# Separate staging buffer for the last block's routed rows, and a new issue schedule for the late GpSimd scatters of a fused attention and mixture-of-experts kernel

A Trainium2 kernel in raw Bass, reviewed for correctness before it was run.

## The reference

~~~python
import numpy as np
import jax
import jax.numpy as jnp
def _softmax(x, axis=-1):
    return jax.nn.softmax(x, axis=axis)
def _gelu(x):
    return jax.nn.gelu(x, approximate=True)
def _silu(x):
    return jax.nn.silu(x)
def _sigmoid(x):
    return jax.nn.sigmoid(x)
def _layernorm(x, axis=-1, eps=1e-05):
    m = jnp.mean(x, axis=axis, keepdims=True)
    v = jnp.var(x, axis=axis, keepdims=True)
    return (x - m) / jnp.sqrt(v + eps)
def _scatter_add(tgt, idx, src, axis=0):
    return tgt.at[idx].add(src)
def _segment_sum(src, seg, n):
    return jax.ops.segment_sum(src, seg, n)
kernel_name = 'mk_sandwich_d1_jaxref_r8_185eba'
def setup_inputs(seed: int=0):
    np.random.seed(seed)
    _w = jnp.asarray
    def _L0_attn_setup():
        import jax, jax.numpy as jnp
        import numpy as np
        import math
        EMBED = 128
        HEADS = 16
        HEAD_DIM = EMBED // HEADS
        HIDDEN = 512
        NUM_BUCKETS = 32
        MAX_DISTANCE = 128
        LN_EPS = 1e-06
        KQ_EPS = 1e-06
        def _rms_norm(xs, weight):
            xf = xs.astype(jnp.float32)
            var = jnp.mean(jnp.square(xf), axis=-1, keepdims=True)
            ys = xs * jax.lax.rsqrt(var + LN_EPS) * weight
            return ys.astype(xs.dtype)
        def _normalize_kq(kq):
            ss = jnp.sum(jnp.square(kq), axis=-1, keepdims=True)
            return kq * jax.lax.rsqrt(ss + KQ_EPS)
        def _rel_position_bucket(rp):
            rp = -jnp.minimum(rp, 0)
            max_exact = NUM_BUCKETS // 2
            is_small = rp < max_exact
            safe = jnp.maximum(rp, 1).astype(jnp.float32)
            large = max_exact + (jnp.log(safe / max_exact) / math.log(MAX_DISTANCE / max_exact) * (NUM_BUCKETS - max_exact)).astype(jnp.int32)
            large = jnp.minimum(large, NUM_BUCKETS - 1)
            return jnp.where(is_small, rp, large)
        key = jax.random.key(seed)
        ks = jax.random.split(key, 8)
        B, S = (2, 256)
        w = 0.02
        return {'x': jax.random.normal(ks[0], (B, S, EMBED), dtype=jnp.float32), 'ln1_w': jnp.ones((EMBED,), jnp.float32), 'Wq': jax.random.normal(ks[1], (EMBED, EMBED), jnp.float32) * w, 'Wk': jax.random.normal(ks[2], (EMBED, EMBED), jnp.float32) * w, 'Wv': jax.random.normal(ks[3], (EMBED, EMBED), jnp.float32) * w, 'rel_bias': jax.random.normal(ks[4], (NUM_BUCKETS, HEADS), jnp.float32) * w, 'scale': jnp.ones((HEADS,), jnp.float32), 'Wo': jax.random.normal(ks[5], (EMBED, EMBED), jnp.float32) * w, 'ln2_w': jnp.ones((EMBED,), jnp.float32), 'W1': jax.random.normal(ks[6], (EMBED, HIDDEN), jnp.float32) * w, 'W2': jax.random.normal(ks[7], (HIDDEN, EMBED), jnp.float32) * w}
    _L0_attn_in = _L0_attn_setup()
    def _L0_ffn_setup():
        import jax, jax.numpy as jnp
        import numpy as np
        H = 128
        I = 352
        E = 8
        TOP_K = 2
        def _moe(hidden_states, router_w, gate_w, up_w, down_w):
            B, S, Hd = hidden_states.shape
            x = hidden_states.reshape(-1, Hd)
            logits = x @ router_w.T
            probs = jax.nn.softmax(logits.astype(jnp.float32), axis=-1)
            top_w, top_idx = jax.lax.top_k(probs, TOP_K)
            top_w = top_w.astype(x.dtype)
            onehot = jax.nn.one_hot(top_idx, E, dtype=x.dtype)
            w_te = jnp.einsum('tk,tke->te', top_w, onehot)
            g = jnp.einsum('th,eih->tei', x, gate_w)
            u = jnp.einsum('th,eih->tei', x, up_w)
            h = jax.nn.silu(g) * u
            y = jnp.einsum('tei,ehi,te->th', h, down_w, w_te)
            return y.reshape(B, S, Hd)
        key = jax.random.key(seed)
        ks = jax.random.split(key, 5)
        s = 0.02
        return {'hidden_states': jax.random.normal(ks[0], (2, 128, H), dtype=jnp.float32), 'router_w': jax.random.normal(ks[1], (E, H), dtype=jnp.float32) * s, 'gate_w': jax.random.normal(ks[2], (E, I, H), dtype=jnp.float32) * s, 'up_w': jax.random.normal(ks[3], (E, I, H), dtype=jnp.float32) * s, 'down_w': jax.random.normal(ks[4], (E, H, I), dtype=jnp.float32) * s}
    _L0_ffn_in = _L0_ffn_setup()
    _d = {'L0_attn_x': _L0_attn_in['x'], 'L0_attn_ln1_w': _L0_attn_in['ln1_w'], 'L0_attn_Wq': _L0_attn_in['Wq'], 'L0_attn_Wk': _L0_attn_in['Wk'], 'L0_attn_Wv': _L0_attn_in['Wv'], 'L0_attn_rel_bias': _L0_attn_in['rel_bias'], 'L0_attn_scale': _L0_attn_in['scale'], 'L0_attn_Wo': _L0_attn_in['Wo'], 'L0_attn_ln2_w': _L0_attn_in['ln2_w'], 'L0_attn_W1': _L0_attn_in['W1'], 'L0_attn_W2': _L0_attn_in['W2'], 'L0_ffn_router_w': _L0_ffn_in['router_w'], 'L0_ffn_gate_w': _L0_ffn_in['gate_w'], 'L0_ffn_up_w': _L0_ffn_in['up_w'], 'L0_ffn_down_w': _L0_ffn_in['down_w']}
    _x0 = _d['L0_attn_x']
    _d['L0_attn_x'] = jax.random.normal(jax.random.fold_in(jax.random.key(seed), 1), (8, 512, 128), dtype=_x0.dtype)
    del _x0
    return _d
def reference(L0_attn_x, L0_attn_ln1_w, L0_attn_Wq, L0_attn_Wk, L0_attn_Wv, L0_attn_rel_bias, L0_attn_scale, L0_attn_Wo, L0_attn_ln2_w, L0_attn_W1, L0_attn_W2, L0_ffn_router_w, L0_ffn_gate_w, L0_ffn_up_w, L0_ffn_down_w):
    def _L0_attn_ref(x, ln1_w, Wq, Wk, Wv, rel_bias, scale, Wo, ln2_w, W1, W2):
        import jax, jax.numpy as jnp
        import numpy as np
        import math
        EMBED = 128
        HEADS = 16
        HEAD_DIM = EMBED // HEADS
        HIDDEN = 512
        NUM_BUCKETS = 32
        MAX_DISTANCE = 128
        LN_EPS = 1e-06
        KQ_EPS = 1e-06
        def _rms_norm(xs, weight):
            xf = xs.astype(jnp.float32)
            var = jnp.mean(jnp.square(xf), axis=-1, keepdims=True)
            ys = xs * jax.lax.rsqrt(var + LN_EPS) * weight
            return ys.astype(xs.dtype)
        def _normalize_kq(kq):
            ss = jnp.sum(jnp.square(kq), axis=-1, keepdims=True)
            return kq * jax.lax.rsqrt(ss + KQ_EPS)
        def _rel_position_bucket(rp):
            rp = -jnp.minimum(rp, 0)
            max_exact = NUM_BUCKETS // 2
            is_small = rp < max_exact
            safe = jnp.maximum(rp, 1).astype(jnp.float32)
            large = max_exact + (jnp.log(safe / max_exact) / math.log(MAX_DISTANCE / max_exact) * (NUM_BUCKETS - max_exact)).astype(jnp.int32)
            large = jnp.minimum(large, NUM_BUCKETS - 1)
            return jnp.where(is_small, rp, large)
        B, S, E = x.shape
        xn = _rms_norm(x, ln1_w)
        q = (xn @ Wq).reshape(B, S, HEADS, HEAD_DIM)
        k = (xn @ Wk).reshape(B, S, HEADS, HEAD_DIM)
        v = (xn @ Wv).reshape(B, S, HEADS, HEAD_DIM)
        q = _normalize_kq(q)
        k = _normalize_kq(k)
        pos = jnp.arange(S, dtype=jnp.int32)
        bucket = _rel_position_bucket(pos[None, :] - pos[:, None])
        bias = rel_bias[bucket]
        bias = jnp.transpose(bias, (2, 0, 1))[None]
        attn = jnp.einsum('bqhd,bkhd->bhqk', q, k) + bias
        attn = attn * scale[None, :, None, None]
        causal = pos[None, :] - pos[:, None] < 0
        attn = jnp.where(causal[None, None], attn, -1000000.0)
        attn = jax.nn.softmax(attn, axis=-1)
        y = jnp.einsum('bhqk,bkhd->bqhd', attn, v).reshape(B, S, E)
        y = y @ Wo + x
        z = _rms_norm(y, ln2_w)
        z = jax.nn.relu(z @ W1) @ W2
        return z + y
    def _L0_ffn_ref(hidden_states, router_w, gate_w, up_w, down_w):
        import jax, jax.numpy as jnp
        import numpy as np
        H = 128
        I = 352
        E = 8
        TOP_K = 2
        def _moe(hidden_states, router_w, gate_w, up_w, down_w):
            B, S, Hd = hidden_states.shape
            x = hidden_states.reshape(-1, Hd)
            logits = x @ router_w.T
            probs = jax.nn.softmax(logits.astype(jnp.float32), axis=-1)
            top_w, top_idx = jax.lax.top_k(probs, TOP_K)
            top_w = top_w.astype(x.dtype)
            onehot = jax.nn.one_hot(top_idx, E, dtype=x.dtype)
            w_te = jnp.einsum('tk,tke->te', top_w, onehot)
            g = jnp.einsum('th,eih->tei', x, gate_w)
            u = jnp.einsum('th,eih->tei', x, up_w)
            h = jax.nn.silu(g) * u
            y = jnp.einsum('tei,ehi,te->th', h, down_w, w_te)
            return y.reshape(B, S, Hd)
        return _moe(hidden_states, router_w, gate_w, up_w, down_w)
    x = L0_attn_x
    x = x + _layernorm(_L0_attn_ref(_layernorm(x, axis=-1), L0_attn_ln1_w, L0_attn_Wq, L0_attn_Wk, L0_attn_Wv, L0_attn_rel_bias, L0_attn_scale, L0_attn_Wo, L0_attn_ln2_w, L0_attn_W1, L0_attn_W2), axis=-1)
    x = x + _layernorm(_L0_ffn_ref(_layernorm(x, axis=-1), L0_ffn_router_w, L0_ffn_gate_w, L0_ffn_up_w, L0_ffn_down_w), axis=-1)
    return x
_drawn_inputs = setup_inputs
def setup_inputs(seed=0):
    import zlib
    import numpy as np
    out = dict(_drawn_inputs(seed))
    spreads = {'L0_attn_ln1_w': (1.0, 0.6), 'L0_attn_scale': (1.0, 0.6), 'L0_attn_ln2_w': (1.0, 0.6)}
    factors = {'L0_attn_Wq': 8.0,
     'L0_attn_Wk': 7.478,
     'L0_attn_Wv': 4.744,
     'L0_attn_rel_bias': 8.0,
     'L0_attn_Wo': 4.157}
    for name, (base, spread) in spreads.items():
        noise = np.random.default_rng([zlib.crc32(name.encode()), seed]).standard_normal(out[name].shape)
        drawn = base * np.exp(spread * noise) if base else spread * noise
        out[name] = jnp.asarray(drawn.astype(out[name].dtype))
    for name, factor in factors.items():
        out[name] = (out[name] * factor).astype(out[name].dtype)
    return out
~~~

## The kernel before

This version passed the check below.

Parts that the change does not touch are left out, as marked.

~~~python
from contextlib import ExitStack
import numpy as np
import concourse.bass as bass
from concourse import mybir
ALU = mybir.AluOpType
ACT = mybir.ActivationFunctionType
AX = mybir.AxisListType.X
F32 = mybir.dt.float32
BF16 = mybir.dt.bfloat16
I32 = mybir.dt.int32
P = 128
NEG = -1.0e30
RING = 16
INNER = 8
ROWS = 72
UNITS = 5
GROUPS = 4
NU = UNITS * GROUPS
LN_EPS = 1e-5
RMS_EPS = 1e-6
KQ_EPS = 1e-6
RSQRT_SEED = float(0x5F3759DF)
PE_AT = (dict(val=1, turn0=4, turn1=8, xt=-5, qk0=-4, qk1=-2, rx=3, logits=4, vsum=1, o0=3, o1=3, yt=5, wo=6, zt=7, h0=8, h1=9, h2=10, h3=10, ffn_a=12, ffn=13, count=6, peel00=5, peel01=6, peel10=9, peel11=10),
    dict(rx=0, logits=1, vsum=0, count=3, o0=1, o1=2, yt=3, wo=5, zt=6, h0=7, h1=7, h2=7, h3=7, ffn_a=8, ffn=8))
ACT_AT = (dict(val=2, seed=1, xt=-6, qk0=-5, qk1=-2, out0=12, out1=1, rx=2, rexp=6, yt=4, ysq=12, zt=7, h0=8, h1=9, h2=10, h3=10, xb2=3, part0=4, half0=4, last0=6, part1=8, half1=9, last1=10, xar=-7, xa=1),
    dict(out1=0, rx=0, xb2=2, rexp=3, yt=4, zt=6, ysq=6, h0=6, h1=6, h2=7, h3=7, xa=3))
DVE_AT = (dict(norm0=-3, norm1=1, norm2=1, lg=2, top2=3, top2b=3, vsum=0, o0=1, o1=1, wo=4, ffn=13, astat=13, place=5, place2=6, tab0=6, tab1=6, tab2=9, ln=16, xstat=16, xb=19),
    dict(lg=1, top2=1, top2b=2, vsum=0, place=3, place2=3, tab0=4, tab1=17, tab2=21, o0=1, o1=2, wo=5, ffn=8, astat=9, ln=12, xstat=13, xb=15))
POOL_AT = (dict(far=9, yroot=11, aroot=14, xroot=19, sc0=5, sc1=10, sc2=13, sc3=17, sc4=22, sc5=24, sc6=27, sc7=29),
    dict(yroot=6, aroot=9, xroot=13, sc0=3, sc1=4, sc2=4, sc3=5, sc4=5, sc5=6, sc6=7, sc7=8))
WEIGHTS_AT = (14, 3)
FIRST = 24
EARLY = 40
TABLE_AT = (0, 1, 2, 3, 6, 7)
PADS_AT = 32
STEPS = 16
M1_USES = ("rx", "logits", "vsum", "o0", "o1", "yt", "wo", "zt", "h0", "h1", "h2", "h3", "ffn", "count")
ROUTE_USES = ("rx", "logits", "count")
# ... lines 39 to 45 left out
def block_kernel(nc, x_d, ln1_d, wq_d, wk_d, wv_d, rel_d, scale_d, wo_d, ln2_d, w1_d, w2_d,
                 router_d, gate_d, up_d, down_d, out_d):
    NB, S, D = x_d.shape
    BUCKETS, H = rel_d.shape
    DH = D // H
    HID = w1_d.shape[1]
    E, I, _ = gate_d.shape
    T = S // P
    NT = NB * T
    NTOK = NB * S
    HC = HID // P
    IC = [(c * P, min(P, I - c * P)) for c in range((I + P - 1) // P)]
    REGION = NTOK + P
    DUMMY = E * REGION
    STILES = (2 * NTOK + E * (P - 1)) // P
    ROW = D + 2
    WEXP = 2 * I + len(IC) * P
    starts = bucket_starts(BUCKETS, 128)
    assert (S, D, DH, T, H) == (512, P, 8, 4, 16)
    UNUSED = STILES - 2 * NTOK // P
    LAST_ROW = DUMMY + (UNUSED - 1) * P
    assert UNUSED <= E
    slots_d = nc.dram_tensor("slots", [E * REGION + E * P, ROW], F32)
    pads_d = nc.dram_tensor("pads", [E * P, ROW], F32)
    ytok_d = nc.dram_tensor("ytok", [2 * NTOK + 2 * E * P, D], F32)
    parts_d = nc.dram_tensor("parts", [2, 2, 3, P, S], BF16)
    toe_d = nc.dram_tensor("toe", [H, 3 * P], F32)
    TW = 2 * P + 3 * P // 4
    assert starts[-1] <= P
    with ExitStack() as ctx:
        def sb(name, shape, dt=F32):
            return ctx.enter_context(nc.sbuf_tensor(name, shape, dt))
        def sem(name):
            return ctx.enter_context(nc.semaphore(name))
        X = sb("X", [P, NT, D])
        XA = sb("XA", [P, T, D])
        WALL0 = 22528
        arena = sb("arena", [P, WALL0 + E * WEXP])
        KS = arena[:, 0:4096].bitcast(BF16).rearrange("p (h t) -> p h t", h=H)
        QS = arena[:, 4096:8192].bitcast(BF16).rearrange("p (h t) -> p h t", h=H)
        TAB = arena[:, 8192:14336].rearrange("p (h c) -> p h c", h=H)
        V2 = [arena[:, at:at + 2048].rearrange("p (t c) -> p t c", t=T) for at in (WALL0, 14336)]
        V2F = [arena[:, at:at + 1024].rearrange("p (t c) -> p t c", t=2) for at in (WALL0 + 2048, 16384)]
        EB = [arena[:, 17408 + 1024 * u:17408 + 1024 * (u + 1)] for u in range(UNITS)]
        PP = arena[:, WALL0 + 3072:WALL0 + 4608].bitcast(BF16).rearrange("p (m c s) -> p m c s", m=2, c=3)
        QK = arena[:, WALL0 + 4608:WALL0 + 5632].rearrange("p (t c) -> p t c", t=T)
        SQ = arena[:, WALL0 + 5632:WALL0 + 6656].rearrange("p (t c) -> p t c", t=T)
        XAR = arena[:, WALL0 + 6656:WALL0 + 7168].rearrange("p (t c) -> p t c", t=T)
        XART = arena[:, WALL0 + 7168:WALL0 + 7680]
        WALL = arena[:, WALL0:WALL0 + E * WEXP]
        assert E * WEXP >= 7680
        WQKV = sb("WQKV", [P, 3 * D])
        WO = sb("WO", [P, D])
        W1 = sb("W1", [P, HID])
        W2 = sb("W2", [P, HC, D])
        RT = sb("RT", [P, E])
        LNW = sb("LNW", [P, 2])
        SCB = sb("SCB", [P, H])
        IDN = sb("IDN", [P, P])
        NIB = sb("NIB", [P, P], BF16)
        TRI = sb("TRI", [P, P])
        ONES = sb("ONES", [P, P])
        ST = sb("ST", [P, NT, 6])
        MV = sb("MV", [P, NT, 2])
        RSR = sb("RSR", [P, 2, NT])
        NM0 = sb("NM0", [P, 2, NT])
        NWA = sb("NWA", [P, P])
        NWB = sb("NWB", [P, P])
        NWC = sb("NWC", [P, P])
        XSUM = sb("XSUM", [P, NB])
        SS = sb("SS", [P, T * 2 * H])
        RSQ = sb("RSQ", [P, T * 2 * H])
        OS = sb("OS", [P, 2, S])
        RD = sb("RD", [P, T, H])
        YN = sb("YN", [P, T, D])
        YT = sb("YT", [P, S])
        Y = sb("Y", [P, T, D])
        VROW = sb("VROW", [1, D])
        ZT = sb("ZT", [P, S])
        H1T = sb("H1T", [P, HC, S])
        A = sb("A", [P, T, D])
        STP = sb("STP", [P, 2, T, 6])
        MVP = sb("MVP", [P, 2, T, 2])
        SSY = sb("SSY", [P, T])
        RZ = sb("RZ", [P, 4, T])
        NM = sb("NM", [P, 2, T])
        MH = sb("MH", [P, 2 * T])
        IDLE = sb("IDLE", [P, P])
        FEPS = sb("FEPS", [P, 1])
        FNW = sb("FNW", [P, 2, 2 * T])
        XBA = sb("XBA", [P, 2, T, 2, ROW])
        XB = [XBA[:, r] for r in range(2)]
        XBT = sb("XBT", [P, S])
        R = 2 * T
        LG = sb("LG", [P, R, E])
        LG2 = sb("LG2", [P, R, E])
        OH = sb("OH", [P, 2, R, E])
        EQ = sb("EQ", [P, R, E])
        REV = sb("REV", [P, R, E])
        MX = sb("MX", [P, 4, R])
        EX = sb("EX", [P, R, E + 1])
        MM = sb("MM", [P, R, E])
        TB = sb("TB", [P, E])
        POS = sb("POS", [P, R, E])
        PSEL = sb("PSEL", [P, 2, R, E])
        POSF = sb("POSF", [P, 2, R])
        IDX = [sb(f"IDX{r}", [P, 2, R], I32) for r in range(2)]
        PADI = sb("PADI", [P, E], I32)
        EROW = sb("EROW", [P, E])
        AE = sb("AE", [P, E + 1])
        NTE = sb("NTE", [P, E], I32)
        NTF = sb("NTF", [P, 4, E])
        SIO = sb("SIO", [P, STILES])
        SRF = sb("SRF", [P, 2, STILES])
        SRI = sb("SRI", [P, 2, STILES], I32)
        yw, ynw = (a[:, :, :].rearrange("p a b -> p (a b)") for a in (Y, YN))
        BR, CMR, RB = yw[0:H, 0:3 * P], yw[0:H, 3 * P:4 * P], ynw[0:H, 0:BUCKETS]
        CMW = yw[:, 3 * P:4 * P]
        GM, SCP = ynw[0:H, P:P + 1], ynw[0:H, P + 1:P + 2]
        h1w = H1T[:, :, :].rearrange("p a b -> p (a b)")
        TOE = h1w[:, 0:4 * TW].rearrange("p (h x) -> p h x", h=4)
        FLIP = h1w[:, 4 * TW:4 * TW + P]
        CF = sb("CF", [P, H])
        WRAW = OS[:, :, :].rearrange("p a b -> p (a b)")[:, 0:3 * D]
        W1R = OS[:, :, :].rearrange("p a b -> p (a b)")[:, 3 * D:3 * D + HID]
        SCM = sb("SCM", [P, 2, max(FIRST, EARLY - FIRST, STILES - EARLY), E])
        XGA = sb("XGA", [P, INNER * ROW])
        YSA = sb("YSA", [P, INNER * D])
        XGB = arena[:, 8192:8192 + (RING - INNER) * ROW]
        YSB = arena[:, 8192 + (RING - INNER) * ROW:8192 + (RING - INNER) * (ROW + D)]
        XG = [a[:, ROW * r:ROW * (r + 1)] for a, n in ((XGA, INNER), (XGB, RING - INNER)) for r in range(n)]
        YS = [a[:, D * r:D * (r + 1)] for a, n in ((YSA, INNER), (YSB, RING - INNER)) for r in range(n)]
        WSX = sb("WSX", [P, 3 * 512])
        WST = [a[:, 512 * k:512 * (k + 1)] for a, n in ((YSA, 2), (XGA, 2), (WSX, 3)) for k in range(n)]
        NST = len(WST)
        PADV = [a[:, 0:E * ROW].rearrange("p (e c) -> p e c", c=ROW) for a in (XGA, WSX)]
        NIC = len(IC)
        CHUNKS = [(P, 0, P * (NIC - 1)), (IC[-1][1], P * (NIC - 1), P * NIC)]
        WSEL = [arena[:, 2 * I * r:2 * I * (r + 1)] for r in range(4)]
        MOE0 = 4 * 2 * I
        XGT = [arena[:, MOE0 + P * r:MOE0 + P * (r + 1)] for r in range(2)]
        SGB = [arena[:, MOE0 + 2 * P + NIC * P * r:MOE0 + 2 * P + NIC * P * (r + 1)] for r in range(2)]
        HTB = [arena[:, MOE0 + 2 * P + NIC * P * (2 + r):MOE0 + 2 * P + NIC * P * (3 + r)] for r in range(2)]
        assert MOE0 + 2 * P + 4 * NIC * P <= 8192
        SC = ctx.enter_context(nc.psum_tensor("SC", [P, 2, 1024], F32))
        OA = ctx.enter_context(nc.psum_tensor("OA", [P, 512], F32))
        M0 = ctx.enter_context(nc.psum_tensor("M0", [P, 512], F32))
        M1S = [ctx.enter_context(nc.psum_tensor(f"M1{r}", [P, 512], F32)) for r in range(2)]
        x_in = [sem(f"x_in{i}") for i in range(4)]
        w_in = sem("w_in")
        rel_in = sem("rel_in")
# ... lines 197 to 275 left out
        HX = NT // 4
        HG = H // GROUPS
        USES0 = 6
        TABS = H * 3 * P // 512
        TAB_BANKS = [SC[:, k // 2, 512 * (k % 2):512 * (k % 2 + 1)] for k in range(4)] + [M1S[k % 2][:, :] for k in range(TABS - 4)]
        TABF = arena[:, 8192:8192 + H * 3 * P]
# ... lines 282 to 308 left out
        FY = [arena[:, 1024 * r:1024 * (r + 1)].rearrange("p (k t d) -> p k t d", k=2, t=T) for r in range(NB)]
        SUMS = [SC[:, 0, 0:512], SC[:, 0, 512:1024], SC[:, 1, 0:512], SC[:, 1, 512:1024], M0[:, :], OA[:, :], M1S[0][:, :], M1S[1][:, :]]
        BY_POOL, BY_TENSOR = (0, 1, 2, 3, 5), (4, 6, 7)
        ROOT_POOL, ROOT_VECTOR = (1, 2), (0, 3)
        NORM_SCALAR, NORM_VECTOR = (1, 0, 3, 2, 5, 6), (7, 4)
        OUT_POOL, OUT_VECTOR = (1, 3, 2, 5), (0, 7, 4, 6)
# ... lines 315 to 317 left out
        def rooted(eng, b):
            if b // 2 in ROOT_POOL:
                eng.wait_ge(f_rstd, ROOT_POOL.index(b // 2) + 1)
            else:
                eng.wait_ge(f_dve_rstd, ROOT_VECTOR.index(b // 2) + 1)
        NBLK = E * I // P
        HIGH = NBLK - 8
# ... lines 325 to 328 left out
        NHI = len(lots)
# ... lines 330 to 332 left out
        NWT = len(lots)
# ... lines 334 to 344 left out
        def copy_lot(copy, i):
# ... lines 346 to 352 left out
            for k, c0, n, at in todo:
                ins = copy(WALL[0:k, at:at + n], M0[0:k, c0:c0 + n])
            ins.then_inc(wt_free, 1)
        def mul_first(eng, g, u):
            e = EB[u].rearrange("p (j c) -> p j c", j=2)
# ... lines 358 to 367 left out
        def store(sp, b):
            if b in OUT_POOL:
                sp.wait_ge(f_out[1], OUT_POOL.index(b) + 1)
            else:
                sp.wait_ge(f_out[0], OUT_VECTOR.index(b) + 1)
            sp.dma_start(out_v[:, T * b:T * (b + 1), :], X[:, T * b:T * (b + 1), :]).then_inc(out_done[b % 2], 16)
        def takes(b, g):
# ... lines 375 to 377 left out
            return 16 * b + 4 * g + more, 12 * b + 3 * g - more
        def lots_at(b, n):
            u = NU * b + n
            first, second = NU * (NB - 2) + WEIGHTS_AT[0], NU * (NB - 1) + WEIGHTS_AT[1]
            i = u - first if u < first + NHI else u - second + NHI if u >= second else -1
            return [i] if 0 <= i < NWT else []
        def early_tile(b, n):
            return [n + STEPS * (b - NB)] if b >= NB else []
        def positions(b):
            return range(NU if b < NB else STEPS if b == NB else EARLY - STEPS)
        def weights_offset(eng, s):
            return eng.value_load(SRI[0:1, 1, s:s + 1], min_val=0, max_val=(E - 1) * WEXP)
        @block.sync
        def _(sp):
# ... lines 392 to 426 left out
            def stack(b):
# ... lines 428 to 447 left out
                for half in range(2):
# ... lines 449 to 451 left out
                    if b > 0:
                        sp.wait_ge(qk_done, NU * (b - 1) + NU // 2 * (half + 1))
                    if b == 0 and half == 0:
                        rows(0, HG, kq_first)
# ... lines 456 to 477 left out
            for r in range(2):
                sp.wait_ge(scattered[r], 16 * (NT - 4 * T))
            for s in range(EARLY):
                if s == FIRST:
                    sp.wait_ge(table_rdy, 2)
                    for r in range(2):
                        sp.wait_ge(scattered[r], 16 * (NT - 2 * T))
                load(s, s % RING, s // RING)
                if s == PADS_AT:
# ... lines 487 to 492 left out
            for r in range(2):
                sp.wait_ge(scattered[r], 16 * NT)
            sp.wait_ge(pad_out, 16 * E)
            for s in range(EARLY, STILES):
# ... lines 497 to 507 left out
        def _(pe):
# ... lines 509 to 545 left out
            def far_bias():
                pe.wait_ge(bias_rows, 1)
                pe.matmul(OA[:, 0:H], BR[:, 3 * P - 1:3 * P].broadcast_to([H, P]), IDN[0:H, 0:H], start=True, stop=True).then_inc(cf_full, 1)
            def table_max(k):
                first = True
# ... lines 551 to 574 left out
            def scores(b, n):
# ... lines 576 to 578 left out
                if NU * b + n >= 2:
                    pe.wait_ge(exp_done, NU * b + n - 1)
                if b == 0 and n == 0:
                    pe.wait_ge(kq_first, 16 * 6)
# ... lines 583 to 640 left out
            def on_m1(body, k):
# ... lines 642 to 656 left out
                elif k == "wo":
# ... lines 658 to 660 left out
                    for t in range(T):
                        mm = pe.matmul(M1[:, P * t:P * (t + 1)], YT[:, P * t:P * (t + 1)], WO[:, :], start=True, stop=True)
                elif k == "zt":
                    pe.wait_ge(*drained(body, "wo"))
                    mm = turn4(M1, Y)
                elif k in ("h0", "h1", "h2", "h3"):
                    c = int(k[1])
                    pe.wait_ge(*drained(body, "zt"))
                    if b == 0 and c == 0:
                        pe.wait_ge(wq_rdy, 2)
                    mm = pe.matmul(M1[:, :], W1[:, P * c:P * (c + 1)], ZT[:, :], start=True, stop=True)
                elif k == "ffn":
                    mm = ffn(body, range(T // 2, T))
                elif k == "rx":
                    pe.wait_ge(xb_rdy, b + 1)
                    for t in range(T):
                        mm = pe.transpose(M1[:, P * t:P * (t + 1)], XB[b % 2][:, t, 0, 0:D], IDN[:, :])
                elif k == "logits":
                    pe.wait_ge(*drained(body, "rx"))
                    for t in range(T):
                        mm = pe.matmul(M1[:, E * t:E * (t + 1)], XBT[:, P * t:P * (t + 1)], RT[:, :], start=True, stop=True)
                else:
                    pe.wait_ge(route_m, b // 2 + 1)
                    pe.matmul(M1[:, 0:R * E], TRI[:, :], MM[:, :, :].rearrange("p t e -> p (t e)"), start=True, stop=False,
                              skip_group_check=True)
                    for t in range(R):
                        mm = pe.matmul(M1[:, E * (t + 1):E * (R + 1)], ONES[:, :],
                                       MM[:, t, :].unsqueeze(1).broadcast_to([P, R - t, E]), start=False, stop=t == R - 1,
                                       skip_group_check=True)
                mm.then_inc(full1(body, k)[0], 1)
            def weights(i):
                if i == 0:
                    pe.wait_ge(m0_free, USES0 * NB)
                else:
                    pe.wait_ge(wt_free, i)
                pe.wait_ge(stg_in[i % NST], 16 * (i // NST + 1))
# ... lines 697 to 700 left out
            def xt(s, r, nload):
                pe.wait_ge(xg_in[r % RING], nload)
                pe.wait_ge(xt_rdy, s)
                pe.transpose(M0[:, 0:P], XG[r % RING][:, 0:D], IDN[:, :]).then_inc(xt_full, 1)
            def gu(s, r):
                pe.wait_ge(wsel_rdy, s + 1)
# ... lines 707 to 730 left out
            def early(s):
                if s == 0:
                    pe.wait_ge(table_rdy, 1)
                    pe.wait_ge(exp_done, NU * NB)
                    pe.wait_ge(wt_free, NWT)
                    pe.wait_ge(xg_in[0], 16)
                    pe.transpose(M0[:, 0:P], XG[0][:, 0:D], IDN[:, :]).then_inc(xt_full, 1)
                    keep_busy(8, SC[:, 1, :])
                if s == 1:
# ... lines 740 to 779 left out
            PRE = PE_AT[0]
# ... lines 781 to 835 left out
        def _(act):
            def exp_unit(b, n):
                u = n % UNITS
                act.wait_ge(qk_done, NU * b + n + 1)
                done = 3 * (GROUPS * b + n // UNITS) + (-2, -2, -1, -1, 0)[u]
                if done > 0:
# ... lines 842 to 915 left out
            def silu(s, r):
                act.wait_ge(gate_full, s + 1)
                for k, c0, c1 in CHUNKS:
                    ins = act.activation(SGB[r % 2][0:k, c0:c1], SC[0:k, r % 2, c0:c1], ACT.Silu)
                ins.then_inc(sg_rdy, 1)
            def evac_y(s, r):
                act.wait_ge(y_full, s + 1)
# ... lines 923 to 933 left out
            PRE = ACT_AT[0]
# ... lines 935 to 957 left out
            for b in range(NB + 2):
                at = ACT_AT[b >= NB]
                for n in positions(b):
# ... lines 961 to 998 left out
                    if n == at["ysq"] and 1 <= b <= NB:
# ... lines 1000 to 1002 left out
                        for t in range(T):
                            ins = act.activation(A[:, t, :], Y[:, t, :], ACT.Square, accum_out=SSY[:, t:t + 1])
                        ins.then_inc(ssy_rdy, 1)
                    for k in uses(b):
                        if k in at and n == at[k]:
                            evac(b, k)
                    if b >= 2 and n == at["xb2"]:
                        act.wait_ge(xb_rdy, b - 1)
                        x2 = XB[b % 2]
                        act.activation(x2[:, :, 1, 0:D], x2[:, :, 0, 0:D], ACT.Copy).then_inc(xb2_rdy, 1)
                    if b % 2 and b >= 3 and n == at["rexp"]:
                        act.wait_ge(route_d, (b - 1) // 2)
                        act.activation(EX[:, :, :], EX[:, :, :], ACT.Exp).then_inc(route_e, 1)
                    for s in early_tile(b, n):
                        if s > 0:
# ... lines 1018 to 1027 left out
            def final_norm(b):
                rooted(act, b)
                for t in range(T):
                    i = T * b + t
                    ins = act.activation(FY[b][:, 0, t, :], summed(b, t), ACT.Identity, bias=NM0[:, 0, i:i + 1],
                                         scale=RSR[:, 0, i:i + 1])
                ins.then_inc(f_ln, 1)
            final_seeds(0)
            final_norm(1)
# ... lines 1037 to 1045 left out
        def _(dve):
            steps = [0]
            def link(ins):
                steps[0] += 1
                ins.then_inc(dve_step, 1)
                dve.wait_ge(dve_step, steps[0])
            def bc(ap, shape):
# ... lines 1053 to 1077 left out
            for m in range(2):
                new = WQKV[:, D * m:D * (m + 1)].rearrange("p (d a b j) -> p a b j d", a=2, b=2, j=4)
                old = WRAW[:, D * m:D * (m + 1)].rearrange("p (a j b d) -> p a b j d", a=2, b=2, j=4)
                for a in range(2):
                    dve.tensor_scalar(new[:, a], old[:, a], LNW[:, 0:1], None, ALU.mult)
            dve.tensor_scalar(WQKV[:, 2 * D:3 * D], WRAW[:, 2 * D:3 * D], LNW[:, 0:1], None, ALU.mult).then_inc(wq_rdy, 1)
            x_roots(0, 0, T)
            dve.wait_ge(rel_in, 16 * N_REL)
# ... lines 1086 to 1099 left out
            link(dve.tensor_tensor_scan(CMR[:, 1:P], BR[:, P + 1:2 * P], BR[:, P + 1:2 * P], NEG, ALU.max, ALU.max))
            dve.tensor_scalar(CMR, CMR, -1.0, None, ALU.mult).then_inc(bias_rows, 1)
            def norm_sums(b):
                dve.wait_ge(m0_free, USES0 * b + 3)
                link(dve.tensor_reduce(SS[:, :].rearrange("p (g h) -> p g h", h=H),
                                       SQ[:, :, :].rearrange("p t c -> p (t c)").rearrange("p (g d h) -> p g h d", d=DH, h=H), AX, ALU.add))
                dve.tensor_scalar(SS[:, :], SS[:, :], KQ_EPS, None, ALU.add).then_inc(ss_rdy, 1)
            def norm_roots(b):
                dve.wait_ge(seed_rdy, 2 * b + 2)
# ... lines 1109 to 1133 left out
            def post(body, k):
# ... lines 1135 to 1148 left out
                elif k == "vsum":
                    dve.tensor_scalar(VROW[0:1, :], M1[0:1, 0:P], 1.0 / S, None, ALU.mult).then_inc(free1(body, k), 1)
                    dve.wait_ge(*drained(body, k))
                elif k == "wo":
# ... lines 1153 to 1173 left out
            def top(b, k):
                if k == 0:
                    dve.wait_ge(*drained(b + 2, "logits"))
                lg = (LG, LG2)[k]
                link(dve.tensor_reduce(MX[:, k, :], lg[:, :, :], AX, ALU.max))
                link(dve.tensor_tensor(EQ[:, :, :], lg[:, :, :], bc(MX[:, k, :], [P, R, E]), ALU.is_equal))
                link(dve.tensor_tensor(EQ[:, :, :], EQ[:, :, :], REV[:, :, :], ALU.mult))
                link(dve.tensor_reduce(MX[:, 2, :], EQ[:, :, :], AX, ALU.max))
                link(dve.tensor_tensor(OH[:, k], EQ[:, :, :], bc(MX[:, 2, :], [P, R, E]), ALU.is_equal))
                if k == 0:
                    link(dve.scalar_tensor_tensor(LG2[:, :, :], OH[:, 0], NEG, LG[:, :, :], ALU.mult, ALU.add))
            def second_best(b):
                top(b, 1)
                dve.tensor_tensor(MM[:, :, :], OH[:, 0], OH[:, 1], ALU.add).then_inc(route_m, 1)
                dve.tensor_tensor(EX[:, :, 0:E], LG[:, :, :], bc(MX[:, 0, :], [P, R, E]), ALU.subtract)
                dve.tensor_tensor(EX[:, :, E], MX[:, 1, :], MX[:, 0, :], ALU.subtract).then_inc(route_d, 1)
            def shares(b):
                q = b // 2
                dve.wait_ge(route_e, q + 1)
                link(dve.tensor_reduce(MX[:, 2, :], EX[:, :, 0:E], AX, ALU.add))
                link(dve.reciprocal(MX[:, 3, :], MX[:, 2, :]))
                w = MX[:, 3, :].rearrange("p (r t) -> p r t", r=2)
                dve.tensor_copy(XBA[:, :, :, 0, D], w)
                dve.tensor_tensor(XBA[:, :, :, 1, D], w, EX[:, :, E].rearrange("p (r t) -> p r t", r=2), ALU.mult).then_inc(route_w, 1)
            def place(b):
                q = b // 2
                dve.wait_ge(*full1(b + 2, "count"))
                M1 = bank1(b + 2, "count")
                link(dve.tensor_tensor(POS[:, :, :], M1[:, 0:R * E].rearrange("p (t e) -> p t e", t=R),
                                       TB[:, :].unsqueeze(1).broadcast_to([P, R, E]), ALU.add))
                dve.tensor_tensor(TB[:, :], TB[:, :], M1[:, R * E:(R + 1) * E], ALU.add).then_inc(free1(b + 2, "count"), 1)
                link(dve.tensor_tensor(PSEL[:, :, :, :], OH[:, :, :, :], POS[:, :, :].unsqueeze(1).broadcast_to([P, 2, R, E]), ALU.mult))
                dve.wait_ge(*drained(b + 2, "count"))
                link(dve.tensor_reduce(POSF[:, :, :], PSEL[:, :, :, :], AX, ALU.add))
                if q >= 2:
                    for r in range(2):
                        dve.wait_ge(scattered[r], 16 * 2 * T * (q - 1))
                dve.tensor_copy(IDX[q % 2][:, :, :], POSF[:, :, :]).then_inc(idx_rdy, 1)
                dve.wait_ge(idx_rdy, q + 1)
            def expert_tiles(last):
                link(dve.tensor_tensor(NTF[:, 0, :], TB[:, :], EROW[:, :], ALU.subtract))
                link(dve.tensor_scalar(NTE[:, :], NTF[:, 0, :], float(P - 1) if last else 0.0, None, ALU.add))
                link(dve.tensor_scalar(NTE[:, :], NTE[:, :], 7, None, ALU.logical_shift_right))
                link(dve.tensor_copy(NTF[:, 0, :], NTE[:, :]))
# ... lines 1218 to 1243 left out
            def hidden(s, r):
                dve.wait_ge(sg_rdy, s + 1)
                dve.wait_ge(up_full, s + 1)
                for k, c0, c1 in CHUNKS:
                    ins = dve.tensor_tensor(HTB[r % 2][0:k, c0:c1], SGB[r % 2][0:k, c0:c1], SC[0:k, r % 2, 512 + c0:512 + c1],
                                            ALU.mult)
                ins.then_inc(h_rdy, 1)
            def select(s):
                if s in (FIRST, EARLY):
                    dve.wait_ge(table_rdy, 2 if s == FIRST else 3)
                dve.tensor_copy(WSEL[s % 4], WALL[:, bass.ds(weights_offset(dve, s), 2 * I)]).then_inc(wsel_rdy, 1)
            def step(s, r):
# ... lines 1256 to 1274 left out
            dve.wait_ge(w2_in, 16 * N_W2)
            dve.tensor_scalar(W1[:, :], W1R, LNW[:, 1:2], None, ALU.mult).then_inc(wq_rdy, 1)
            dve.wait_ge(const_rdy, 1)
            dve.tensor_copy(TB[:, :], EROW[:, :])
            ones_at_first(0)
            PRE = DVE_AT[0]
            if PRE["norm0"] < 0:
                norm_sums(1)
            for b in range(NB + 2):
                at = DVE_AT[b >= NB]
                for n in positions(b):
                    if b == 0 and n == TABLE_AT[-1] + 2:
                        ones_at_first(1)
                    if b < NB and (n % UNITS in (0, 2, 4) or n % UNITS == 1 and takes(b, n // UNITS)):
                        dve.wait_ge(exp_done, NU * b + n + 1)
                        mul(b, n)
                    if b == NB - 1 and n == NU - 2:
                        dve.wait_ge(qk_done, NU * NB)
                        dve.wait_ge(wt_free, NWT)
                        dve.wait_ge(table_rdy, 1)
# ... lines 1295 to 1334 left out
                    if 1 <= b <= NB:
# ... lines 1336 to 1343 left out
                        if n == at["ln"]:
                            dve.wait_ge(a_rstd, c + 1)
                            for t in range(T):
                                last = dve.tensor_scalar(A[:, t, :], A[:, t, :], MVP[:, 0, t, 0:1], RZ[:, 1, t:t + 1],
                                                         ALU.subtract, ALU.mult)
                            link(last)
                        if n == at["xstat"] + (b == NB - 1):
                            x1 = X[:, T * c:T * (c + 1), :]
                            link(dve.tensor_tensor(x1, x1, A[:, :, :], ALU.add))
                            stats(x1, 1, x1_stat)
                        if n == at["xb"]:
                            dve.wait_ge(x1_rstd, c + 1)
                            if c >= 2:
                                dve.wait_ge(scattered[c % 2], 16 * 2 * T * (c // 2))
                            for t in range(T):
                                last = dve.tensor_scalar(XB[c % 2][:, t, 0, 0:D], X[:, T * c + t, :], MVP[:, 1, t, 0:1],
                                                         RZ[:, 2, t:t + 1], ALU.subtract, ALU.mult)
                            last.then_inc(xb_rdy, 1)
                    for s in early_tile(b, n):
                        if s > 0:
                            step(s, s % RING)
            for s in range(EARLY, STILES):
                step(s, s % RING)
            def stats_of(b):
                if b in BY_TENSOR:
                    dve.wait_ge(sum_full, BY_TENSOR.index(b) + 1)
                else:
                    dve.wait_ge(f_sum, BY_POOL.index(b) + 1)
                for t in range(T):
                    last = dve.bn_stats(ST[:, T * b + t, :], summed(b, t))
# ... lines 1374 to 1396 left out
            def residual(b):
                if b in NORM_VECTOR:
                    dve.wait_ge(f_dve_ln, NORM_VECTOR.index(b) + 1)
                else:
                    dve.wait_ge(f_ln, NORM_SCALAR.index(b) + 1)
                x1 = X[:, T * b:T * (b + 1), :]
                dve.tensor_tensor(x1, x1, FY[b][:, 0], ALU.add).then_inc(f_out[0], 1)
# ... lines 1404 to 1428 left out
        def _(pool):
            steps = [0]
            def link(ins):
                steps[0] += 1
                ins.then_inc(pool_step, 1)
                pool.wait_ge(pool_step, steps[0])
            pool.memset(IDN[:, :], 0.0)
# ... lines 1436 to 1447 left out
            pool.affine_select(out=NIB[:, :], in_=NIB[:, :], compare_op=ALU.not_equal, fill=-1.0, base=0,
                               pattern=[[-1, P]], channel_multiplier=1).then_inc(nib_rdy, 1)
            pool.wait_ge(nib_rdy, 1)
            pool.memset(IDLE[:, :], 0.0).then_inc(const_rdy, 1)
            link(pool.memset(FLIP, 0.0))
            pool.affine_select(out=FLIP.rearrange("p (i m) -> p i m", m=32), in_=FLIP.rearrange("p (i m) -> p i m", m=32),
# ... lines 1454 to 1461 left out
            for k, v in enumerate(PADV):
                link(pool.memset(v, 0.0))
                pool.iota(v[:, :, D + 1].bitcast(I32), pattern=[[P, E]], base=2 * NTOK + k * E * P, channel_multiplier=1
                          ).then_inc(dummy_rdy, 1)
            def far_values(b):
# ... lines 1467 to 1473 left out
                                              V2[b % 2][:, t, :].rearrange("p (h s) -> p h s", h=H),
                                              CF[:, :].unsqueeze(2).broadcast_to([P, H, 32]), ALU.mult)
                last.then_inc(v2f_rdy, 1)
            def inv_root(k, src, scale, eps, done):
                link(pool.tensor_scalar(RZ[:, k, :], src, scale, eps, ALU.mult, ALU.add))
                pool.tensor_tensor(RZ[:, k, :], RZ[:, k, :], MH[:, 0:T], ALU.pow).then_inc(done, 1)
            def scatter(b, t):
                r = b % 2
                if t == 0:
                    pool.wait_ge(xb2_rdy, b + 1)
                    pool.wait_ge(xb_rdy, b + 1)
                    pool.iota(XB[r][:, :, :, D + 1].bitcast(I32), pattern=[[1, T], [T, 2]], base=2 * S * b,
                              channel_multiplier=2 * T).then_inc(dest_rdy, 1)
                    pool.wait_ge(dest_rdy, b + 1)
                    pool.wait_ge(idx_rdy, b // 2 + 1)
                    pool.wait_ge(route_w, b // 2 + 1)
                for k in range(2):
                    if b >= NB - 4:
                        pause()
                    pool.indirect_dma_start(out=slots_d.ap(), out_offset=bass.IndirectOffsetOnAxis(ap=IDX[b // 2 % 2][:, k, T * r + t:T * r + t + 1], axis=0),
                                            in_=XB[r][:, t, k, :], in_offset=None).then_inc(scattered[r], 16)
            def pause():
                link(pool.memset(IDLE[:, :], 0.0))
            def put(s, r):
                pause()
                pool.wait_ge(ys_rdy, s + 1)
                pool.indirect_dma_start(out=ytok_d.ap(),
                                        out_offset=bass.IndirectOffsetOnAxis(ap=XG[r][:, D + 1:D + 2].bitcast(I32), axis=0),
                                        in_=YS[r], in_offset=None).then_inc(ys_out[r], 16)
            far_values(0)
            pool.wait_ge(tab_rdy, 1)
            PRE = POOL_AT[0]
            for b in range(NB + 2):
                at = POOL_AT[b >= NB]
                for n in positions(b):
                    g, u = divmod(n, UNITS)
                    if b < NB and (u == 3 or u == 1 and not takes(b, g)):
                        pool.wait_ge(exp_done, NU * b + n + 1)
                        if b == 0 and n == NU // 2 + 1:
                            pool.wait_ge(tab_rdy, 2)
                        if u == 1:
                            mul_first(pool, g, 1).then_inc(mul_pool, 1)
                        else:
                            for i in mul_mid(pool, g, 1):
                                i.then_inc(mul_pool, 1)
                    if 1 <= due(PRE["far"], b, n) < NB:
                        far_values(due(PRE["far"], b, n))
                    if 1 <= b <= NB:
                        c = b - 1
                        if n == at["yroot"]:
                            pool.wait_ge(ssy_rdy, c + 1)
                            inv_root(0, SSY[:, :], 1.0 / D, RMS_EPS, yroot_rdy)
                        if n == at["aroot"]:
                            pool.wait_ge(a_stat, c + 1)
                            inv_root(1, MVP[:, 0, :, 1], 1.0, LN_EPS, a_rstd)
                        if n == at["xroot"]:
                            pool.wait_ge(x1_stat, c + 1)
                            inv_root(2, MVP[:, 1, :, 1], 1.0, LN_EPS, x1_rstd)
                    for body in (b - 1, b):
                        if body % 2 and body >= 3:
                            for k in range(2 * T):
                                if n + NU * (b - body) == POOL_AT[body >= NB][f"sc{k}"]:
                                    scatter(body - 3 + k // T, k % T)
                    for s in early_tile(b, n):
                        if s >= 1:
                            put(s - 1, (s - 1) % RING)
            for s in range(EARLY - 1, STILES):
                put(s, s % RING)
            def add_pair(b):
                pool.wait_ge(yt_in[b], 16)
                pool.tensor_tensor(FY[b][:, 0], FY[b][:, 0], FY[b][:, 1], ALU.add).then_inc(f_sum, 1)
            def residual(b):
                if b in NORM_VECTOR:
                    pool.wait_ge(f_dve_ln, NORM_VECTOR.index(b) + 1)
                else:
                    pool.wait_ge(f_ln, NORM_SCALAR.index(b) + 1)
                x1 = X[:, T * b:T * (b + 1), :]
                pool.tensor_tensor(x1, x1, FY[b][:, 0], ALU.add).then_inc(f_out[1], 1)
# ... lines 1552 to 1572 left out
_INS = ['L0_attn_x', 'L0_attn_ln1_w', 'L0_attn_Wq', 'L0_attn_Wk', 'L0_attn_Wv', 'L0_attn_rel_bias', 'L0_attn_scale',
        'L0_attn_Wo', 'L0_attn_ln2_w', 'L0_attn_W1', 'L0_attn_W2', 'L0_ffn_router_w', 'L0_ffn_gate_w', 'L0_ffn_up_w',
        'L0_ffn_down_w']
def kernel(**inputs):
# ... lines 1577 to 1580 left out
    for name in _INS:
        a = np.ascontiguousarray(inputs[name])
        arrays[f"in_{name}"] = a
        args.append(nc.dram_tensor(f"in_{name}", a.shape, mybir.dt.from_np(a.dtype), kind="ExternalInput").ap())
    x = inputs['L0_attn_x']
    out = nc.dram_tensor("out", x.shape, mybir.dt.from_np(np.dtype(x.dtype)), kind="ExternalOutput")
# ... lines 1587 to 1590 left out
~~~

## The change

The last block's normalised rows (block 7 of 8) move out of the two-deep `XB` ring into `XBL`, a view over the attention exp buffers that are finished by then. VectorE therefore no longer waits for block 5's scatters before it writes block 7. Block 5's eight scatter DMAs can then be spread one by one over the first sixteen expert tiles, and blocks 6 and 7 are scattered together once their routing is known. The GpSimd pause before each late indirect DMA becomes two one-column memsets instead of one of 128 columns.

~~~diff
--- before.py
+++ after.py
@@ -26,10 +26,12 @@
     dict(out1=0, rx=0, xb2=2, rexp=3, yt=4, zt=6, ysq=6, h0=6, h1=6, h2=7, h3=7, xa=3))
 DVE_AT = (dict(norm0=-3, norm1=1, norm2=1, lg=2, top2=3, top2b=3, vsum=0, o0=1, o1=1, wo=4, ffn=13, astat=13, place=5, place2=6, tab0=6, tab1=6, tab2=9, ln=16, xstat=16, xb=19),
     dict(lg=1, top2=1, top2b=2, vsum=0, place=3, place2=3, tab0=4, tab1=17, tab2=21, o0=1, o1=2, wo=5, ffn=8, astat=9, ln=12, xstat=13, xb=15))
 POOL_AT = (dict(far=9, yroot=11, aroot=14, xroot=19, sc0=5, sc1=10, sc2=13, sc3=17, sc4=22, sc5=24, sc6=27, sc7=29),
-    dict(yroot=6, aroot=9, xroot=13, sc0=3, sc1=4, sc2=4, sc3=5, sc4=5, sc5=6, sc6=7, sc7=8))
+    dict(yroot=6, aroot=9, xroot=13))
 WEIGHTS_AT = (14, 3)
+LATE5_AT = (2, 4, 6, 8, 10, 12, 14, 15)
+LATE67_AT = 3
 FIRST = 24
 EARLY = 40
 TABLE_AT = (0, 1, 2, 3, 6, 7)
 PADS_AT = 32
@@ -186,8 +188,9 @@
         XGT = [arena[:, MOE0 + P * r:MOE0 + P * (r + 1)] for r in range(2)]
         SGB = [arena[:, MOE0 + 2 * P + NIC * P * r:MOE0 + 2 * P + NIC * P * (r + 1)] for r in range(2)]
         HTB = [arena[:, MOE0 + 2 * P + NIC * P * (2 + r):MOE0 + 2 * P + NIC * P * (3 + r)] for r in range(2)]
         assert MOE0 + 2 * P + 4 * NIC * P <= 8192
+        XBL = arena[:, 17408:17408 + 2 * T * ROW].rearrange("p (t k c) -> p t k c", t=T, k=2)
         SC = ctx.enter_context(nc.psum_tensor("SC", [P, 2, 1024], F32))
         OA = ctx.enter_context(nc.psum_tensor("OA", [P, 512], F32))
         M0 = ctx.enter_context(nc.psum_tensor("M0", [P, 512], F32))
         M1S = [ctx.enter_context(nc.psum_tensor(f"M1{r}", [P, 512], F32)) for r in range(2)]
@@ -380,8 +383,10 @@
             u = NU * b + n
             first, second = NU * (NB - 2) + WEIGHTS_AT[0], NU * (NB - 1) + WEIGHTS_AT[1]
             i = u - first if u < first + NHI else u - second + NHI if u >= second else -1
             return [i] if 0 <= i < NWT else []
+        def xb(b):
+            return XBL if b == NB - 1 else XB[b % 2]
         def early_tile(b, n):
             return [n + STEPS * (b - NB)] if b >= NB else []
         def positions(b):
             return range(NU if b < NB else STEPS if b == NB else EARLY - STEPS)
@@ -673,9 +678,9 @@
                     mm = ffn(body, range(T // 2, T))
                 elif k == "rx":
                     pe.wait_ge(xb_rdy, b + 1)
                     for t in range(T):
-                        mm = pe.transpose(M1[:, P * t:P * (t + 1)], XB[b % 2][:, t, 0, 0:D], IDN[:, :])
+                        mm = pe.transpose(M1[:, P * t:P * (t + 1)], xb(b)[:, t, 0, 0:D], IDN[:, :])
                 elif k == "logits":
                     pe.wait_ge(*drained(body, "rx"))
                     for t in range(T):
                         mm = pe.matmul(M1[:, E * t:E * (t + 1)], XBT[:, P * t:P * (t + 1)], RT[:, :], start=True, stop=True)
@@ -1007,9 +1012,9 @@
                         if k in at and n == at[k]:
                             evac(b, k)
                     if b >= 2 and n == at["xb2"]:
                         act.wait_ge(xb_rdy, b - 1)
-                        x2 = XB[b % 2]
+                        x2 = xb(b - 2)
                         act.activation(x2[:, :, 1, 0:D], x2[:, :, 0, 0:D], ACT.Copy).then_inc(xb2_rdy, 1)
                     if b % 2 and b >= 3 and n == at["rexp"]:
                         act.wait_ge(route_d, (b - 1) // 2)
                         act.activation(EX[:, :, :], EX[:, :, :], ACT.Exp).then_inc(route_e, 1)
@@ -1191,11 +1196,17 @@
                 q = b // 2
                 dve.wait_ge(route_e, q + 1)
                 link(dve.tensor_reduce(MX[:, 2, :], EX[:, :, 0:E], AX, ALU.add))
                 link(dve.reciprocal(MX[:, 3, :], MX[:, 2, :]))
-                w = MX[:, 3, :].rearrange("p (r t) -> p r t", r=2)
-                dve.tensor_copy(XBA[:, :, :, 0, D], w)
-                dve.tensor_tensor(XBA[:, :, :, 1, D], w, EX[:, :, E].rearrange("p (r t) -> p r t", r=2), ALU.mult).then_inc(route_w, 1)
+                w, e = MX[:, 3, :].rearrange("p (r t) -> p r t", r=2), EX[:, :, E].rearrange("p (r t) -> p r t", r=2)
+                if 2 * q + 2 < NB:
+                    dve.tensor_copy(XBA[:, :, :, 0, D], w)
+                    dve.tensor_tensor(XBA[:, :, :, 1, D], w, e, ALU.mult).then_inc(route_w, 1)
+                else:
+                    for r in range(2):
+                        dve.tensor_copy(xb(2 * q + r)[:, :, 0, D], w[:, r])
+                        ins = dve.tensor_tensor(xb(2 * q + r)[:, :, 1, D], w[:, r], e[:, r], ALU.mult)
+                    ins.then_inc(route_w, 1)
             def place(b):
                 q = b // 2
                 dve.wait_ge(*full1(b + 2, "count"))
                 M1 = bank1(b + 2, "count")
@@ -1352,12 +1363,12 @@
                             link(dve.tensor_tensor(x1, x1, A[:, :, :], ALU.add))
                             stats(x1, 1, x1_stat)
                         if n == at["xb"]:
                             dve.wait_ge(x1_rstd, c + 1)
-                            if c >= 2:
+                            if 2 <= c < NB - 1:
                                 dve.wait_ge(scattered[c % 2], 16 * 2 * T * (c // 2))
                             for t in range(T):
-                                last = dve.tensor_scalar(XB[c % 2][:, t, 0, 0:D], X[:, T * c + t, :], MVP[:, 1, t, 0:1],
+                                last = dve.tensor_scalar(xb(c)[:, t, 0, 0:D], X[:, T * c + t, :], MVP[:, 1, t, 0:1],
                                                          RZ[:, 2, t:t + 1], ALU.subtract, ALU.mult)
                             last.then_inc(xb_rdy, 1)
                     for s in early_tile(b, n):
                         if s > 0:
@@ -1476,25 +1487,28 @@
                 last.then_inc(v2f_rdy, 1)
             def inv_root(k, src, scale, eps, done):
                 link(pool.tensor_scalar(RZ[:, k, :], src, scale, eps, ALU.mult, ALU.add))
                 pool.tensor_tensor(RZ[:, k, :], RZ[:, k, :], MH[:, 0:T], ALU.pow).then_inc(done, 1)
-            def scatter(b, t):
+            def scatter(b, t, choices=(0, 1)):
                 r = b % 2
-                if t == 0:
+                if t == 0 and 0 in choices:
+                    if b == NB - 1:
+                        pool.wait_ge(scattered[r], 16 * 2 * T * (b // 2))
                     pool.wait_ge(xb2_rdy, b + 1)
                     pool.wait_ge(xb_rdy, b + 1)
-                    pool.iota(XB[r][:, :, :, D + 1].bitcast(I32), pattern=[[1, T], [T, 2]], base=2 * S * b,
+                    pool.iota(xb(b)[:, :, :, D + 1].bitcast(I32), pattern=[[1, T], [T, 2]], base=2 * S * b,
                               channel_multiplier=2 * T).then_inc(dest_rdy, 1)
                     pool.wait_ge(dest_rdy, b + 1)
                     pool.wait_ge(idx_rdy, b // 2 + 1)
                     pool.wait_ge(route_w, b // 2 + 1)
-                for k in range(2):
+                for k in choices:
                     if b >= NB - 4:
                         pause()
                     pool.indirect_dma_start(out=slots_d.ap(), out_offset=bass.IndirectOffsetOnAxis(ap=IDX[b // 2 % 2][:, k, T * r + t:T * r + t + 1], axis=0),
-                                            in_=XB[r][:, t, k, :], in_offset=None).then_inc(scattered[r], 16)
+                                            in_=xb(b)[:, t, k, :], in_offset=None).then_inc(scattered[r], 16)
             def pause():
-                link(pool.memset(IDLE[:, :], 0.0))
+                for _ in range(2):
+                    link(pool.memset(IDLE[:, 0:1], 0.0))
             def put(s, r):
                 pause()
                 pool.wait_ge(ys_rdy, s + 1)
                 pool.indirect_dma_start(out=ytok_d.ap(),
@@ -1529,12 +1543,17 @@
                         if n == at["xroot"]:
                             pool.wait_ge(x1_stat, c + 1)
                             inv_root(2, MVP[:, 1, :, 1], 1.0, LN_EPS, x1_rstd)
                     for body in (b - 1, b):
-                        if body % 2 and body >= 3:
+                        if body % 2 and 3 <= body < NB:
                             for k in range(2 * T):
-                                if n + NU * (b - body) == POOL_AT[body >= NB][f"sc{k}"]:
+                                if (b < NB or k < T) and n + NU * (b - body) == PRE[f"sc{k}"]:
                                     scatter(body - 3 + k // T, k % T)
+                    if b == NB and n in LATE5_AT:
+                        scatter(NB - 3, LATE5_AT.index(n) // 2, (LATE5_AT.index(n) % 2,))
+                    if b == NB + 1 and n == LATE67_AT:
+                        for k in range(2 * T):
+                            scatter(NB - 2 + k // T, k % T)
                     for s in early_tile(b, n):
                         if s >= 1:
                             put(s - 1, (s - 1) % RING)
             for s in range(EARLY - 1, STILES):
~~~

## The check

The check is the build for the chip, then a run in the instruction-level simulator with its race detector on. The run must end, and the outputs must be finite and agree with the reference within bounds. The ways it can end:

A. it passes
B. a data race: two accesses to the same memory (SBUF, PSUM or DRAM) that nothing orders, a PSUM bank conflict among them
C. a semaphore race: a wait that different increments can meet, or an increment or clear that is not ordered with a wait and can change what the wait sees
D. deadlock or hang: instructions wait on each other for ever, whether the build finds the cycle, the simulator stops, or the run times out
E. NaN or inf turns up in an output or on the way
F. wrong values: finite, but they differ from the reference by more than the check allows
G. a read of memory that was never written or still holds another tile's data, or an access out of bounds
H. the build refuses the kernel: no space, an operand or instruction that the hardware rules do not allow, or a check of the builder such as low-precision accumulation
I. the chip stops the program with an error

## The review, before the run

Numbers used: NB=8, T=4, NT=32, ROW=130, NU=20. Each block makes 8 scatter DMAs, which add 128 to `scattered[b % 2]`.

**Memory under XBL.** `arena[:, 17408:17408 + 2 * T * ROW]` is words 17408 to 18448, which is all of `EB[0]` and 16 words of `EB[1]`.
- `V2F[1]` ends at 17408, `XGB`/`YSB` end at 10256, the MoE scratch ends below 8192 and `WALL` starts at 22528. `FY` takes 0 to 8192.
- The first XBL write is VectorE at b=8, n=15, after `dve.wait_ge(x1_rstd, c + 1)` with c=7.
- That statistic derives from block 7's ffn and attention output. TensorE's last reads of EB, and the ScalarE and GpSimd writes they waited for, therefore come earlier.
- Nothing shown writes this range afterwards. This overlay deserves the least trust, because some arena users may sit in omitted lines.

**Every user of block 7's rows is redirected.** These are the VectorE normalise, the TensorE `rx` transposes, the ScalarE second copy (`xb(b - 2)`, b=9 gives 7), the weights in `shares`, the GpSimd iota and the DMA source.
- `shares` matters most, because the old write over `XBA` at q=3 would hit `XB[1]` while block 5 may still be in flight. The new branch writes only `xb(6)` and `xb(7)`.
- `XB[0]` is free by then, because c=6 still waits `scattered[0] >= 384`.
- The last `tensor_tensor` carries `route_w`, so the earlier VectorE instructions precede it in the same queue, as before.
- All 130 columns are written before the scatter: 0 to 127 by VectorE and ScalarE, 128 by `shares`, 129 by the iota.

**Scatter count.** Bodies 3 and 5 are unchanged.
- Body 7 issues sc0 to sc3 at b=7 (5, 10, 13, 17). At b=8, `k < T` would need n+20 to equal one of those, so nothing repeats.
- `LATE5_AT` has eight distinct entries below 16, giving t=0..3 with choices 0 and 1 once each. The setup runs once, on entry 0.
- Body 9 is excluded by `body < NB`, and `LATE67_AT` covers blocks 6 and 7. Each semaphore reaches 512, and `dest_rdy` rises in block order.

**Semaphore meaning.** SP waits for 384 at tile 24, meaning blocks 0 to 5 are complete. Without the old VectorE wait, block 7's increments could stand in for block 5's.
- `pool.wait_ge(scattered[r], 16 * 2 * T * (b // 2))` is 384 for block 7 and closes that.
- Block 6 is held by VectorE's c=6 wait. Block 5 is held by c=5's wait for 256.

**IDX reuse.** q=3 writes `IDX[1]` after a wait for 256 (blocks 2 and 3). Block 5's late scatters read `IDX[0]`, which nobody writes again.

**Deadlock.** Block 5 at b=8 needs idx, weights and second copy from b=7, and block 4 already needed that idx and those weights.
- At b=9, n=3, puts up to 17 have been issued. Blocks 6 and 7 need ScalarE's `xb2` (n=2), `rexp` (n=3) and VectorE's `place` (n=3).
- Those engines are then near tile 19, whose ring reuse needs only puts near 3. `scatter(6, 0)` already waited for `idx_rdy` and `route_w` at n=3. A new wait at n=3 is `xb2_rdy` 8, which follows from c=7.
- SP at tile 24 needs put 8 and block 5, both issued before the end of b=8. Load 34 is the first to need put 18, and the scatters do not need it.

**DRAM.** Tiles below 24 and below 40 are gated by the same counts as before. Later scatters target other rows of `slots_d`.

**Pause.** Both one-column memsets are linked, so `pool_step` matches its own count. No visible line reads `IDLE`.

**Build and numerics.** XBL has the shape of `XB[r]`, [P, T, 2, ROW]. The fp32 to int32 bitcast keeps the element size, and `w[:, r]` is [P, T] against a [P, T] output. `xb` is defined before the engine bodies. No visible code asks `POOL_AT[1]` for a removed key. The arithmetic is unchanged.

Chances: A 0.87, B 0.05, C 0.02, D 0.02, E 0.005, F 0.01, G 0.01, H 0.01, I 0.005.

Forecast: A

## The result

The version passed the check. It also gave the right result on a Trainium2 chip.

## Which parts matter

Each of these was run through the same check:

- the change without its part at lines 1195 to 1359 (from `w = MX[:, 3, :].rearrange("p (r t) -> p r t", r=2)`) of the kernel before: gave wrong values ("output 0 (8, 512, 128): relative error 1.786e-01 (under 2e-2 is asked for); farthest at (7, 295, 101): 1.8749381303787231 for -2.7124788761138916")

## Why

The change takes block 7's rows out of `XB[1]`. For this to work, every user of those rows must move, the new memory must be idle, and the semaphore counts must keep their meaning. NB is 8, T is 4 and ROW is 130.

**All users move together.** `xb(b)` returns `XBL if b == NB - 1 else XB[b % 2]`. It serves the VectorE normalise, the TensorE `rx` transposes, the ScalarE copy (`x2 = xb(b - 2)`), the weights in `shares`, the GpSimd iota and the DMA source.

The run with a part left out shows this for VectorE. With the VectorE lines put back as before, VectorE writes block 7 to `XB[1]` while the others read `XBL`. That run gave wrong values, farthest at (7, 295, 101), which lies in block 7. Since `XBL` overlays `EB`, which had been written with exponentials, stale but finite data there fits the result.

That run also restored the wait `if c >= 2:`. For c=7 this is 384 on `scattered[1]`, so block 5's scatters were over before VectorE wrote `XB[1]` again. It therefore does not test the new freedom from that wait, nor `shares` alone.

**The overlay is idle.** `XBL` covers words 17408 to 18448: all of `EB[0]` and 16 words of `EB[1]`. `V2F[1]` ends at 17408, and `XGB` with `YSB` ends at 10256. The first write follows `dve.wait_ge(x1_rstd, c + 1)` with c=7, which derives from block 7's attention output and so from its last exponentials. Some arena users may be in omitted lines; the clean pass with the race detector on is the evidence for those.

**Weights.** For q=3, `shares` writes `xb(6)` and `xb(7)` separately. A write over all of `XBA` would put block 7's weights into `XB[1]` while block 5 may still be read by DMA. That slip alone was not run.

**Counts.** Each block makes eight scatters, worth 128.
- Body 7 issues sc0 to sc3 during block 7. At b=8 the test `(b < NB or k < T)` drops sc4 to sc7, which would fall at n=2, 4, 7 and 9.
- `LATE5_AT` then issues block 5's eight scatters once each.
- `3 <= body < NB` excludes body 9, and `LATE67_AT` issues blocks 6 and 7.
- Both semaphores end at 512, as `sp.wait_ge(scattered[r], 16 * NT)` needs. Without the test `(b < NB or k < T)`, block 5 would be scattered twice (not run).

**Which increments a wait counts.** SP waits for 384 at tile 24. VectorE used to hold block 7 back until block 5's scatters had landed. Now `pool.wait_ge(scattered[r], 16 * 2 * T * (b // 2))` does so, with 384 for b=7. Without it, increments from block 7 could meet that wait in place of block 5's (not run).

**Setup runs once.** `if t == 0 and 0 in choices:` keeps the second call for t=0 from repeating the iota and raising `dest_rdy` again. Testing only `t == 0` would rewrite column D + 1 while the first DMA could still be reading it (not run).

**Indices.** Block 5 reads `IDX[0]`; q=3 writes `IDX[1]` after a wait for 256, which is blocks 0 to 3.

**Progress.** SP needs block 5's scatters before it loads tile 24, and all of them are issued by n=15 of b=8, while tile 15 is in hand. Blocks 6 and 7 go out at tile 19, before the load of tile 40 that needs them.

The evidence does not settle whether the schedule gains time, or what the changed `pause` contributes.

## On a chip

This version also gave the right result on a Trainium2 chip, but one right run does not show that every timing is safe. The Trainium skill's page "VectorE: DVE Perf Modes" reports stale same-engine reads on silicon where no semaphore stands between writer and reader; here the new writes to `XBL` are handed to their readers through `xb_rdy`, `xb2_rdy`, `route_w` and `dest_rdy`, as the code shows.

## The review in hindsight

The forecast was right. The deciding step was "Every user of block 7's rows is redirected", which lists the users engine by engine. The run with the VectorE part left out shows what one unmoved engine costs: wrong values in block 7.

The second useful step was to ask what the removed VectorE wait had protected besides the buffer. The review saw that 384 on `scattered[1]` could otherwise be met by block 7's increments, and found the GpSimd wait that replaces it.

It said that `shares` "matters most", because the old write would hit `XB[1]` under block 5. The code supports the danger, but no run isolates it. The run shown removed the normalise target and the wait condition along with it, so the missing rows in `XBL` are enough to explain that failure.

Naming the overlay as the place of least trust was fair, since some users of `arena` are in omitted lines.

## What to carry to other kernels

When one trip's data moves to another buffer, list every writer and reader on every engine and check that all choose the buffer by the same rule. If the new memory was written earlier, a missed user can give finite wrong values rather than a report of an unwritten read, as fits the run with the VectorE part left out. When a wait is removed, also ask which later waits on the same semaphore relied on it to tell one group of increments from another. For overlapping DMAs the Trainium skill's page "DMA: Bandwidth & Descriptors" gives the same warning: increments of a later DMA can fill the count meant for an earlier one.
